# A change to a kernel

A Trainium2 kernel in raw Bass. Each change is traced through the code before it is run; then its result is given, and at the end why.

## The inputs

From the reference program:

~~~python
kernel_name = 'mk_flamingo_gated_d1_seqx_r2_793fd1'
~~~

The reference program's inputs, by name, type and shape:

~~~text
x: float32 [4, 1024, 1024]
ctx_1024: float32 [4, 1024, 512]
g_xattn: float32 [1]
g_ffn: float32 [1]
L0_xattn_in_proj_w: float32 [1024, 512]
L0_xattn_conv_w: float32 [1024, 4]
L0_xattn_conv_b: float32 [1024]
L0_xattn_x_proj_w: float32 [64, 1024]
L0_xattn_dt_proj_w: float32 [1024, 32]
L0_xattn_dt_proj_b: float32 [1024]
L0_xattn_A_log: float32 [1024, 16]
L0_xattn_D: float32 [1024]
L0_ffn_gate_w: float32 [32, 1024]
L0_ffn_gate_bias: float32 [32]
L0_ffn_w1: float32 [32, 1024, 512]
L0_ffn_w2: float32 [32, 512, 1024]
L0_ffn_w3: float32 [32, 1024, 512]
L0_ffn_shared_gate: float32 [1024, 1024]
L0_ffn_shared_up: float32 [1024, 1024]
L0_ffn_shared_down: float32 [1024, 1024]
~~~

## The kernel

This version passes the check below. Parts that the changes do not touch are left out, as marked.

~~~python
from contextlib import ExitStack
import concourse.bass as bass
from concourse import mybir
P = 128
B, L, DM = 4, 1024, 512
DI, NST, DR, DC = 1024, 16, 32, 4
H, F, FS = 1024, 512, 1024
NE, TOPK, NG, TG = 32, 4, 4, 2
CAP = 2 * (2 * 512 * TOPK // NE)
NT = B * L
SCALE, EPS = 2.0, 1e-5
ET = DI // P
KD = DM // P
KH = H // P
# ... lines 15 to 17 left out
HB = 512
NEWTON = 3
# ... lines 20 to 23 left out
TB = 32
NC = L // TB
# ... lines 26 to 33 left out
def after(eng, sem, value):
    if isinstance(value, int):
        if value > 0:
            eng.wait_ge(sem, value)
    else:
        assert value.min_val > 0
        eng.wait_ge(sem, value)
# ... lines 41 to 57 left out
class Steps:
    def __init__(self, eng, sem, per):
        self.eng, self.sem, self.per, self.n, self.turn = eng, sem, per, 0, 0
    def start(self, turn):
        self.turn, self.n = turn, 0
# ... lines 63 to 66 left out
    def then(self, ins, gate=None):
# ... lines 68 to 70 left out
        if gate is not None:
            self.eng.sem_inc(gate, 1)
def inverse_root(st, dve, y, var, tmp):
    st.then(dve.tensor_scalar(tmp[:, 0:1], var, EPS, None, ALU.add))
    st.then(dve.tensor_scalar(tmp[:, 1:2].bitcast(I32), tmp[:, 0:1].bitcast(I32), 1, None, ALU.arith_shift_right))
    st.then(dve.tensor_scalar(y.bitcast(I32), tmp[:, 1:2].bitcast(I32), -1.0, float(0x5F3759DF), ALU.mult, ALU.add))
    for _ in range(NEWTON):
        st.then(dve.scalar_tensor_tensor(out=tmp[:, 1:2], in0=y, scalar=y, in1=tmp[:, 0:1], op0=ALU.mult, op1=ALU.mult))
        st.then(dve.tensor_scalar(tmp[:, 1:2], tmp[:, 1:2], -0.5, 1.5, ALU.mult, ALU.add))
        st.then(dve.tensor_tensor(y, y, tmp[:, 1:2], ALU.mult))
def inverse_roots(st, dve, y, var, tmp):
    st.then(dve.tensor_scalar(tmp[:, 0, :], var, EPS, None, ALU.add))
    st.then(dve.tensor_scalar(tmp[:, 1, :].bitcast(I32), tmp[:, 0, :].bitcast(I32), 1, None, ALU.arith_shift_right))
    st.then(dve.tensor_scalar(y.bitcast(I32), tmp[:, 1, :].bitcast(I32), -1.0, float(0x5F3759DF), ALU.mult, ALU.add))
    for _ in range(NEWTON):
        st.then(dve.tensor_tensor(tmp[:, 1, :], y, y, ALU.mult))
        st.then(dve.tensor_tensor(tmp[:, 1, :], tmp[:, 1, :], tmp[:, 0, :], ALU.mult))
        st.then(dve.tensor_scalar(tmp[:, 1, :], tmp[:, 1, :], -0.5, 1.5, ALU.mult, ALU.add))
        st.then(dve.tensor_tensor(y, y, tmp[:, 1, :], ALU.mult))
def mamba_inputs(nc, io, dr):
# ... lines 91 to 101 stand in the diff
        a_neg = sb("a_neg", [P, ET, NST + 1])
        ident = sb("ident1", [P, P])
# ... lines 104 to 122 stand in the diff
        vT = psV[:].rearrange("p (t c) -> p t c", c=P)
        s_w = sem("p1_weights")
        s_first = sem("p1_first_operands")
        s_w2 = sem("p1_in_proj_rest")
        s_ctx = sem("p1_ctx_loaded")
        s_psx = sem("p1_in_projected")
        s_cv = sem("p1_conv_steps")
        s_conv = sem("p1_conv_done")
# ... lines 131 to 136 stand in the diff
        s_exp = sem("p1_exp_done")
        s_ln = sem("p1_ln_done")
        s_cs = sem("p1_correction_steps")
        s_cor = sem("p1_correction")
        s_lc = sem("p1_log1p")
        s_dl = sem("p1_delta")
        s_du = sem("p1_du")
        s_dutr = sem("p1_du_transposed")
        s_duhi = sem("p1_du_heads")
        s_dulo = sem("p1_du_rests")
        s_dust = [sem(f"p1_du_stored{i}") for i in range(2)]
        s_st = [sem(f"p1_delta_stored{i}") for i in range(SR)]
        s_ust = [sem(f"p1_u_stored{i}") for i in range(2 * ET)]
        s_xs = sem("p1_x_loaded_for_stats")
        s_bn = sem("p1_bn_stats")
        s_fence = sem("p1_dve_gate")
        s_mv = sem("p1_mean_and_variance")
        s_rt = sem("p1_root_steps")
        s_z = sem("p1_z_scales")
        s_xz = [sem(f"p1_xz_loaded{i}") for i in range(2)]
        s_sz = sem("p1_gate")
        s_sztr = sem("p1_gate_transposed")
        s_szev = sem("p1_gate_copied")
        s_szst = sem("p1_gate_stored")
        s_bttr = sem("p1_b_transposed")
        s_bthi = sem("p1_b_heads")
        s_btlo = sem("p1_b_rests")
        s_btst = sem("p1_b_stored")
        s_a = sem("p1_a")
        s_a2 = sem("p1_a2")
        s_ast = sem("p1_a_stored")
        block = ctx.enter_context(nc.Block())
        f32 = lambda ap: ap.bitcast(F32)
        def steps(body):
            for s in range(Q + DUT + 1):
                body(s)
        def on_tile(s, lag, do):
            if 0 <= s - lag < Q:
                do(s - lag)
        def passed(s, lag):
            return min(max(s - lag + 1, 0), Q)
        def batch_at(s, et):
            return s // ET - 1 if s % ET == et and 0 < s // ET <= B else None
        def u_at(q, start=0, size=L):
            return u[:, (q // ET) % 2, q % ET, start:start + size]
        def times_u(eng, q):
# ... lines 183 to 195 stand in the diff
                sp.dma_start(dst, src).then_inc(s_w, 16)
            sp.dma_start(ctxT[:, 0, :, HB:L], ctx_src[0][:, :, HB:L]).then_inc(s_ctx, 16)
            sp.dma_start(w_in[:, :, HB:DI], w_src[:, :, HB:DI]).then_inc(s_w2, 16)
            def x_tile(q):
                return io["x"][q // ET, (q % ET) * P:(q % ET + 1) * P, :]
            def load_stats(q):
                after(sp, s_bn, q)
                sp.dma_start(xs[:], x_tile(q)).then_inc(s_xs, 16)
            def load_z(q):
                after(sp, s_sztr, q - 1)
                sp.dma_start(xz[:, q % 2, :], x_tile(q)).then_inc(s_xz[q % 2], 16)
            def load_ctx(b):
                after(sp, s_psx, (b - 1) * ET)
                sp.dma_start(ctxT[:, b % 2], ctx_src[b]).then_inc(s_ctx, 16)
            def store_u(q):
                sp.wait_ge(s_u, q + 1)
                sp.dma_start(dr["u"][q], u_at(q)).then_inc(s_ust[q % (2 * ET)], 16)
            def store_c(b):
                sp.wait_ge(s_xd, b + 1)
                sp.dma_start(dr["c"][b], xd[DR + NST:DR + 2 * NST, :]).then_inc(s_cst, 16)
            def store_b(b):
                sp.wait_ge(s_bthi, b + 1)
                sp.wait_ge(s_btlo, b + 1)
                for c in range(4):
                    sp.dma_start(dr["bT"][b, c].rearrange("(t p) n -> p t n", p=P), f32(bT[:, c % 2])).then_inc(s_btst, 16)
            def store_delta(q):
                sp.wait_ge(s_dl, q + 1)
                sp.dma_start(dr["dl"][q], rbuf[:, q % SR, :]).then_inc(s_st[q % SR], 16)
            def store_gate(q):
                sp.wait_ge(s_szev, q + 1)
                sp.dma_start(dr["szT"][q], szT[:]).then_inc(s_szst, 16)
            def store_du(q):
                for part, ready in ((0, s_duhi), (1, s_dulo)):
                    sp.wait_ge(ready, q + 1)
                    sp.dma_start(dr["duT"][q, part].rearrange("(t p) e -> p t e", p=P), f32(duT[:, part]))\
                        .then_inc(s_dust[part], 16)
            def step(s):
                on_tile(s, 0, load_stats)
                on_tile(s, DUT, store_du)
                if s % ET == 1 and s // ET + 1 < B:
                    load_ctx(s // ET + 1)
                on_tile(s, XP, store_u)
                on_tile(s, LOG + 1, store_delta)
                b = batch_at(s, 3)
                if b is not None:
                    store_c(b)
                b = batch_at(s, 4)
                if b is not None:
                    store_b(b)
                on_tile(s, ZS - 1, load_z)
                on_tile(s, SZT, store_gate)
# ... lines 247 to 250 left out
            sp.wait_ge(s_cst, 16 * B)
            sp.wait_ge(s_btst, 64 * B)
            for s in s_ust:
                sp.wait_ge(s, 16 * B // 2)
            for s in s_st:
                sp.wait_ge(s, 16 * Q // SR)
            for s in (*s_dust, s_szst):
                sp.wait_ge(s, 16 * Q)
        @block.tensor
        def _(pe):
            pe.wait_ge(s_first, 32)
            def in_proj(q, hb):
                b, et = q // ET, q % ET
                if et == 0 and hb == 0 and b:
                    pe.wait_ge(s_ctx, b * 16 + 16)
                if q == 0 and hb == 1:
                    pe.wait_ge(s_ctx, 16)
                if q == HB // P and hb == 0:
                    pe.wait_ge(s_w2, 16)
                if hb == 0:
                    after(pe, s_conv, q - 1)
                for k in range(KD):
                    mm = pe.matmul(psX[q % 2][:, hb * HB:(hb + 1) * HB], w_in[:, k, et * P:(et + 1) * P],
                                   ctxT[:, b % 2, k, hb * HB:(hb + 1) * HB], start=(k == 0), stop=(k == KD - 1))
                if hb:
                    mm.then_inc(s_psx, 1)
# ... lines 277 to 340 stand in the diff
                after(act, s_btst, b * 64)
                act.activation(bT[:, 0], vT[:, :, 0:NST], ACT.Copy).then_inc(s_bthi, 1)
            def u_silu(q):
# ... lines 344 to 351 stand in the diff
            def gate_copy(q):
                act.wait_ge(s_sztr, q + 1)
                after(act, s_szst, q * 16)
                act.activation(szT[:], vT, ACT.Copy).then_inc(s_szev, 1)
# ... lines 356 to 368 stand in the diff
                    for e in (q - 1, q):
                        act.activation(ebuf[:, e % SR, :], ebuf[:, e % SR, :], ACT.Exp, scale=-1.0).then_inc(s_exp, 1)
                    act.wait_ge(s_exp, q + 1)
                    after(act, s_dl, q - SR + 1)
                    for e in (q - 1, q):
                        act.activation(lbuf[:, e % SR, :], ebuf[:, e % SR, :], ACT.Ln, bias=1.0).then_inc(s_ln, 1)
            def step(s):
                on_tile(s, DUT, du_head)
                on_tile(s, USILU, u_silu)
                on_tile(s, ZS, z_silu)
                b = batch_at(s, 2)
# ... lines 380 to 389 stand in the diff
            cv = Steps(dve, s_cv, DC - 1)
            cs = Steps(dve, s_cs, 1)
            rt = Steps(dve, s_rt, 3 + 4 * NEWTON)
            def gate_stats(q):
                dve.wait_ge(s_xs, q * 16 + 16)
                after(dve, s_mv, q)
                dve.bn_stats(stats[:, 0:6], xs[:, 0:HB])
# ... lines 397 to 413 stand in the diff
                after(dve, s_ust[q % (2 * ET)], (q // (2 * ET)) * 16)
                after(dve, s_du, q - 2 * ET + 1)
                cv.start(q)
                cv.then(dve.tensor_scalar(u_at(q), px[:, :], conv_w[:, et, DC - 1:DC], conv_b[:, et:et + 1],
                                          ALU.mult, ALU.add))
                for k in range(1, DC):
                    ins = dve.scalar_tensor_tensor(out=u_at(q, k, L - k), in0=px[:, 0:L - k],
                                                   scalar=conv_w[:, et, DC - 1 - k:DC - k], in1=u_at(q, k, L - k),
                                                   op0=ALU.mult, op1=ALU.add)
                    if k < DC - 1:
                        cv.then(ins)
                    else:
                        ins.then_inc(s_conv, 1)
                cv.end()
            def correction(q):
                cs.start(q)
                dve.wait_ge(s_exp, q + 1)
                dve.wait_ge(s_ln, q + 1)
                after(dve, s_cor, q)
                cs.then(dve.tensor_scalar(cbuf[:], ebuf[:, q % SR, :], 1.0, 1.0, ALU.add, ALU.subtract))
                dve.tensor_tensor(ebuf[:, q % SR, :], ebuf[:, q % SR, :], cbuf[:], ALU.subtract).then_inc(s_cor, 1)
# ... lines 435 to 441 stand in the diff
                dve.tensor_tensor(bT[:, 1], vT[:, :, 0:NST], f32(bT[:, 0]), ALU.subtract).then_inc(s_btlo, 1)
# ... lines 443 to 457 stand in the diff
            steps(step)
        @block.gpsimd
        def _(pool):
            def delta(q):
                e = q % SR
                pool.wait_ge(s_ln, q + 1)
# ... lines 464 to 469 stand in the diff
            steps(lambda s: on_tile(s, LOG, delta))
def selective_scan(nc, io, dr):
    with ExitStack() as ctx:
        sb = lambda name, shape, dt=F32: ctx.enter_context(nc.sbuf_tensor(name, shape, dt))
        sem = Semaphores(nc, ctx)
        NU = B * ET
        SETS = NU * NST
        PARTS = 4
        CP = NC // PARTS
        HR = 3
        AHEAD, BEHIND = 3, 6
        GATED, ADDED, SKIPPED = 1, 3, 8
        ident = sb("ident2", [P, P])
        skip = sb("skip", [P, P])
        gate = sb("gate2", [P, 1])
        m = sb("m", [P, NST // GN, NC, TB, GN], F32R)
        duT = sb("du_taps", [P, NC, P], F32R)
        c = sb("c", [P, NST, L])
        ad = sb("ad", [P, 2, NST + 1])
        dl = sb("dl", [P, 2, L])
        dbu = sb("dbu", [P, 2, GN, L])
        h = sb("h", [P, HR, L])
        aux = sb("aux", [P, ET, P])
        xl = sb("xl", [P, ET, P])
        da = [ctx.enter_context(nc.psum_tensor(f"da{i}", [P, L], F32)) for i in range(2)]
        psb = ctx.enter_context(nc.psum_tensor("psb", [P, CP, TB, GN], F32))
        psy = ctx.enter_context(nc.psum_tensor("psy", [P, ET, P], F32))
# ... lines 497 to 525 left out
        def _(sp):
# ... lines 527 to 530 left out
            def load_du(i, r):
                after(sp, s_mm, (i - 1) * NST + NST - PARTS + r + 1 if i else 0)
                for k in range(4):
                    sp.dma_start(f32(duT[k * TB:(k + 1) * TB, r * CP:(r + 1) * CP, :]),
                                 dr["duT"][i, k // 2].rearrange("(k p) e -> p k e", p=TB)[:, r * CP:(r + 1) * CP, :])\
                        .then_inc(s_du[r], 16)
            def load_m(b, g):
# ... lines 538 to 541 left out
                src = dr["bT"][b].rearrange("k (c t) n -> k c t n", t=TB)
                for t in range(TB):
                    sp.dma_start(f32(m[t::TB, g, :, t, :]), src[:, :, t, g * GN:(g + 1) * GN]).then_inc(s_m[g], 16)
# ... lines 545 to 547 left out
            def tile_of(ap, b, et):
                return ap[b].rearrange("(t p) (e c) -> e p t c", p=P, c=P)[et]
# ... lines 550 to 555 left out
            def load_x(i):
                after(sp, s_xst, i * 16)
                sp.dma_start(xl[:], tile_of(io["x"], i // ET, i % ET)).then_inc(s_xl, 16)
# ... lines 559 to 576 left out
            for i in range(NU):
                b = i // ET + 1
                turn = i % ET == ET - 1 and b < B
# ... lines 580 to 608 left out
        def _(act):
            act.dma_start(gate[:], io["g_x"].partition_broadcast(P)).then_inc(s_c, 16)
            act.dma_start(ident[:], io["ident"]).then_inc(s_c, 16)
            act.wait_ge(s_c, 32)
            act.activation(gate[:], gate[:], ACT.Tanh).then_inc(s_gate, 1)
            def copy_input(k):
# ... lines 615 to 619 left out
                act.activation(dbu[:, g % 2, :, r * CP * TB:(r + 1) * CP * TB],
                               psb[:].rearrange("p c t n -> p n (c t)"), ACT.Copy).then_inc(s_ev, 1)
            def unit(i, n, k):
# ... lines 623 to 627 left out
                if n == 2:
                    after(act, s_skip, i)
                    act.activation(skip[:], ident[:], ACT.Copy, scale=ad[:, i % 2, NST:NST + 1]).then_inc(s_sk, 1)
# ... lines 631 to 634 left out
        def _(dve):
            for g in (0, 2):
                dve.memset(f32(m[:, g]), 0.0).then_inc(s_zero[g], 1)
            def gate_tile(i):
                dve.wait_ge(s_szl, i * 16 + 16)
                dve.wait_ge(s_ys, i * NST + NST)
                dve.scalar_tensor_tensor(out=aux[:], in0=psy[:], scalar=gate[:, 0:1], in1=aux[:],
                                         op0=ALU.mult, op1=ALU.mult).then_inc(s_gated, 1)
            def unit(i, n, k):
# ... lines 644 to 646 left out
                dve.tensor_tensor_scan(h[:, k % HR, :], da[k % 2][:, :], dbu[:, (k // GN) % 2, k % GN, :], 0.0, ALU.mult,
                                       ALU.add).then_inc(s_scan, 1)
# ... lines 649 to 654 left out
        def _(pool):
            for g in (1, 3):
                pool.memset(f32(m[:, g]), 0.0).then_inc(s_zero[g], 1)
            def add_x(i):
                pool.wait_ge(s_gated, i + 1)
                pool.wait_ge(s_xl, i * 16 + 16)
                pool.tensor_tensor(xl[:], xl[:], aux[:], ALU.add).then_inc(s_x1, 1)
            def unit(i, n, k):
# ... lines 663 to 665 left out
                pool.tensor_tensor(h[:, k % HR, :], h[:, k % HR, :], c[:, n, :], ALU.mult).then_inc(s_hc, 1)
# ... lines 667 to 671 left out
        def _(pe):
            pe.wait_ge(s_c, 32)
            def multiply_b(k):
# ... lines 675 to 680 left out
                for j in range(CP):
                    mm = pe.matmul(psb[:, j], duT[:, r * CP + j, :], m[:, g, r * CP + j], start=True, stop=True)
                mm.then_inc(s_mm, 1)
            def add_state(k):
# ... lines 685 to 688 left out
                for t in range(ET):
                    mm = pe.matmul(psy[:, t, :], h[:, k % HR, t * P:(t + 1) * P], ident[:], is_transpose=True,
                                   start=(n == 0 and t % 4 == 0), stop=(n == NST - 1 and t % 4 == 3))
                mm.then_inc(s_ys, 1)
                if n == SKIPPED:
                    pe.wait_ge(s_sk, i + 1)
                    pe.wait_ge(s_ut, i * 16 + 16)
                    for t in range(ET):
                        mm = pe.matmul(psy[:, t, :], ut[:, t * P:(t + 1) * P], skip[:], start=False, stop=False)
                    mm.then_inc(s_skip, 1)
# ... lines 699 to 703 left out
def shared_pass(nc, io, dr, part, slots, weights, out=None):
    route = part == 0
    with ExitStack() as ctx:
        nm = lambda name: f"{name}_s{part}"
        sb = lambda name, shape, dt=F32: ctx.enter_context(nc.sbuf_tensor(nm(name), shape, dt))
        ps = lambda name, shape: ctx.enter_context(nc.psum_tensor(nm(name), shape, F32))
        named = Semaphores(nc, ctx)
        sem = lambda name: named(nm(name))
        EG = NE // NG
        KF = HB // P
        WN = KH * HB
        raw = sb("raw", [P, 2, WN])
        wsp = sb("wsp", [P, 3, 2, WN], F32R)
        ident = sb("ident", [P, P])
# ... lines 718 to 721 left out
        sg = sb("sg", [P, HB])
        hT = sb("hT", [P, 2, KF, P], F32R)
        ac = sb("ac", [P, 2, H])
        psG, psU = ps("psG", [P, HB]), ps("psU", [P, HB])
        psO, psX, psH = ps("psO", [P, H]), ps("psXT", [P, 2, 4, P]), ps("psH", [P, KF, P])
        if route:
            psR = ps("psR", [P, HB])
# ... lines 729 to 732 left out
            bias = sb("bias", [P, NE])
# ... lines 734 to 739 left out
            stats, mv, root, rstd = sb("stats", [P, 12]), sb("mv", [P, 2]), sb("root", [P, 2]), sb("rstd", [P, 1])
# ... lines 741 to 755 left out
        NC = 8 if route else 2
# ... lines 757 to 783 left out
        if out is not None:
# ... lines 785 to 791 left out
        def _(sp):
            consts = [(gate[:], io["g_f"].partition_broadcast(P)), (ident[:], io["ident"])]
            if route:
                consts += [(tri[:], io["tri"]), (iota[:], io["iota"].partition_broadcast(P)),
                           (lower[:].rearrange("p a b -> p (a b)"), io["lower"].partition_broadcast(P)),
                           (bias[:], io["gate_b"].partition_broadcast(P)), (tok[:], io["tok"]),
                           (gw[:], io["gate_w"].rearrange("(k p) e -> p k e", p=P))]
            for dst, src in consts:
                sp.dma_start(dst, src).then_inc(s_c, 16)
# ... lines 801 to 806 left out
            cols = slice(part * HB, (part + 1) * HB)
            for m, src in enumerate((io["w_sg"][:, cols], io["w_su"][:, cols], io["w_sd"][cols, :])):
                blocks = (KF if m == 2 else KH) // 2
                for half in range(2):
                    if m == 2:
                        sp.wait_ge(s_wlo, half + 1)
                    sp.dma_start(raw[:, m % 2, halves[half]].rearrange("p (k f) -> p k f", k=blocks),
                                 src.rearrange("(h k p) f -> h p k f", h=2, p=P)[half]).then_inc(s_raw[m % 2][half], 16)
# ... lines 815 to 837 left out
        if route:
            @block.gpsimd
            def _(pool):
# ... lines 841 to 846 left out
                def pair(j):
                    for par in range(2):
                        t, first, early, last = split(j, par)
                        if not (isinstance(j, int) and j == 0):
                            pool.wait_ge(s_sct[par], j * 16 * TOPK)
                            pool.tensor_tensor(tok[:, par:par + 1], tok[:, par:par + 1], step[:], ALU.add).then_inc(s_tok, 1)
# ... lines 853 to 881 left out
        def _(pe):
# ... lines 883 to 885 left out
            def x_transpose(t, par, j):
# ... lines 887 to 891 left out
                for k in range(KH):
                    mm = pe.transpose(psX[:, k // 4, k % 4, :], xn[:, par, k * P:(k + 1) * P], ident[:])
                mm.then_inc(s_xtr, 1)
            def product(dst, lhs, rhs, done):
                for n, (l, r) in enumerate(zip(lhs, rhs)):
                    pe.matmul(dst, l[0], r[0], start=(n == 0), stop=False)
                    pe.matmul(dst, l[0], r[1], start=False, stop=False)
                    mm = pe.matmul(dst, l[1], r[0], start=False, stop=(n == len(lhs) - 1))
                if done is not None:
                    mm.then_inc(done, 1)
            def up(dst, m, par, done):
                product(dst[:], [[xT[:, par, c, k, :] for c in range(2)] for k in range(KH)],
                        [[wsp[:, m, c, k * HB:(k + 1) * HB] for c in range(2)] for k in range(KH)], done)
            def down(t):
                pe.wait_ge(s_hlo, t + 1)
                after(pe, s_ac if route else s_half, t)
                for hb in range(H // HB):
                    product(psO[:, hb * HB:(hb + 1) * HB], [[hT[:, c, k, :] for c in range(2)] for k in range(KF)],
                            [[wsp[:, 2, c, k * H + hb * HB:k * H + (hb + 1) * HB] for c in range(2)] for k in range(KF)],
                            s_d if hb else None)
            def pair(j):
                for par in range(2):
# ... lines 914 to 919 left out
                    if route:
                        after(pe, s_posr, t)
                        for k in range(KH):
                            mm = pe.matmul(psR[:, 0:NE], xTf[:, par, k, :], gw[:, k, :], start=(k == 0), stop=(k == KH - 1))
                        mm.then_inc(s_lg, 1)
# ... lines 925 to 942 left out
            def h_transpose(t):
                pe.wait_ge(s_h, t + 1)
                after(pe, s_hlo, t)
                for k in range(KF):
                    mm = pe.transpose(psH[:, k, :], sg[:, k * P:(k + 1) * P], ident[:])
                mm.then_inc(s_htr, 1)
# ... lines 949 to 953 left out
        def _(act):
            act.wait_ge(s_c, 16 * NC)
            act.activation(gate[:], gate[:], ACT.Tanh).then_inc(s_tanh, 1)
            def x_head(t, par):
                act.wait_ge(s_xtr, t + 1)
                after(act, s_u, t - 1)
                for hb in range(2):
                    ks = slice(4 * hb, 4 * hb + 4)
                    act.activation(xT[:, par, 0, ks, :], psX[:, hb], ACT.Copy).then_inc(s_xhi, 1)
                    if route:
                        act.activation(xTf[:, par, ks, :], psX[:, hb], ACT.Copy).then_inc(s_xhi, 1)
# ... lines 965 to 981 left out
            def h_head(t):
                act.wait_ge(s_htr, t + 1)
                after(act, s_d, t)
                act.activation(hT[:, 0], psH[:], ACT.Copy).then_inc(s_hhi, 1)
            def scaled_out(t, j, par):
                act.wait_ge(s_d, t + 1)
                after(act, s_acst[par], j * 16)
                act.activation(ac[:, par, :], psO[:], ACT.Copy, scale=gate[:, 0:1]).then_inc(s_ac, 1)
            x_head(0, 0)
            for m in range(3):
                for half in range(2):
                    act.wait_ge(s_raw[m % 2][half], 16 * (m // 2 + 1))
                    act.activation(wsp[:, m, 0, halves[half]], raw[:, m % 2, halves[half]], ACT.Copy).then_inc(s_whi, 1)
# ... lines 995 to 1002 left out
        def _(dve):
            f32 = lambda ap: ap.bitcast(F32)
            XH = 4 if route else 2
            def x_rest(t, par):
                for hb in range(2):
                    ks = slice(4 * hb, 4 * hb + 4)
                    dve.wait_ge(s_xhi, XH * t + XH // 2 * (hb + 1))
                    dve.tensor_tensor(xT[:, par, 1, ks, :], psX[:, hb], f32(xT[:, par, 0, ks, :]), ALU.subtract)\
                        .then_inc(s_xlo, 1)
            def h_rest(t):
                dve.wait_ge(s_hhi, t + 1)
                dve.tensor_tensor(hT[:, 1], psH[:], f32(hT[:, 0]), ALU.subtract).then_inc(s_hlo, 1)
            def multiply(t):
                dve.wait_ge(s_sg, t + 1)
                dve.wait_ge(s_u, t + 1)
                dve.tensor_tensor(sg[:], sg[:], psU[:], ALU.mult).then_inc(s_h, 1)
            def finish(t, j, par):
                dve.wait_ge(s_acl[par], j * 32 + 32)
                dve.wait_ge(s_y[par], j * 16 * TOPK + 16 * TOPK)
                for k in range(TOPK):
                    if k:
                        dve.wait_ge(s_sum, t * SUMS + k)
                    dve.scalar_tensor_tensor(out=ac[:, par, :], in0=y[:, par, k, :], scalar=weights[:, bass.ds(t * TOPK + k, 1)],
                                             in1=ac[:, par, :], op0=ALU.mult, op1=ALU.add).then_inc(s_sum, 1)
                dve.wait_ge(s_d, t + 1)
                dve.scalar_tensor_tensor(out=x1t[:, par, :], in0=psO[:], scalar=gate[:, 0:1], in1=x1t[:, par, :],
                                         op0=ALU.mult, op1=ALU.add).then_inc(s_half, 1)
                dve.wait_ge(s_half, t + 1)
                dve.wait_ge(s_sum, t * SUMS + TOPK)
                dve.tensor_tensor(ac[:, par, :], ac[:, par, :], x1t[:, par, :], ALU.add).then_inc(s_sum, 1)
# ... lines 1033 to 1037 left out
            def norm(t, j, par):
# ... lines 1039 to 1041 left out
                dve.bn_stats(stats[:, 0:6], xt[:, par, 0:HB])
                ln.then(dve.bn_stats(stats[:, 6:12], xt[:, par, HB:H]), s_fence)
                ln.then(dve.bn_aggr(mv[:], stats[:]))
                inverse_root(ln, dve, rstd[:], mv[:, 1:2], root)
                after(dve, s_xtr, t - 1)
                after(dve, s_xnst[par], j * 16)
                dve.tensor_scalar(xn[:, par, :], xt[:, par, :], mv[:, 0:1], rstd[:], ALU.subtract,
                                  ALU.mult).then_inc(s_xn, 1)
                ln.end()
            def choose(t):
# ... lines 1052 to 1054 left out
                st.then(dve.tensor_scalar(scores[:], th[:], 0.5, 0.5, ALU.mult, ALU.add))
                st.then(dve.tensor_tensor(scf, scores[:], bias[:], ALU.add), s_fence)
# ... lines 1057 to 1059 left out
                st.then(dve.tensor_tensor(gs[:], gm[:, :, 0], gm[:, :, 1], ALU.add))
# ... lines 1061 to 1064 left out
                st.then(dve.tensor_tensor(eq[:], eq[:], lower[:], ALU.mult))
                st.then(dve.tensor_tensor(gt[:], gt[:], eq[:], ALU.add))
                st.then(dve.tensor_reduce(rank[:], gt[:], AX, ALU.add))
                st.then(dve.tensor_scalar(rank[:], rank[:], float(TG), None, ALU.is_lt))
                st.then(dve.tensor_tensor(sc[:], sc[:], rank[:].unsqueeze(2).to_broadcast([P, NG, EG]), ALU.mult), s_fence)
# ... lines 1070 to 1075 left out
                dve.tensor_reduce(mask[:], oh[:].rearrange("p k e -> p e k"), AX, ALU.add).then_inc(s_mask, 1)
                st.then(dve.tensor_tensor(ow[:], oh[:], scores[:].unsqueeze(1).to_broadcast([P, TOPK, NE]), ALU.mult))
                st.then(dve.tensor_reduce(w4[:], ow[:], AX, ALU.add))
                st.then(dve.tensor_reduce(ws[:, 0:1], w4[:], AX, ALU.add))
                st.then(dve.tensor_scalar(ws[:, 0:1], ws[:, 0:1], 1e-20, None, ALU.add))
                st.then(dve.reciprocal(ws[:, 1:2], ws[:, 0:1]))
                st.then(dve.tensor_scalar(w4[:], w4[:], ws[:, 1:2], gate2[:, 0:1], ALU.mult, ALU.mult))
                assert st.n == CHOICE
            def queue(t, j, par):
                st.resume(t, CHOICE)
                dve.wait_ge(s_pos, t + 1)
                dve.tensor_tensor(ow[:], oh[:], psR[:, NE:2 * NE].unsqueeze(1).to_broadcast([P, TOPK, NE]),
                                  ALU.mult).then_inc(s_posr, 1)
                dve.wait_ge(s_mask, t + 1)
                dve.wait_ge(s_posr, t + 1)
                dve.tensor_tensor(run[:], run[:], mask[:], ALU.add).then_inc(s_run, 1)
                dve.wait_ge(s_run, t + 1)
                st.then(dve.tensor_reduce(pos[:], ow[:], AX, ALU.add))
                st.then(dve.tensor_scalar(over[:], pos[:], float(CAP), float(DROPPED), ALU.is_ge, ALU.mult))
                st.then(dve.scalar_tensor_tensor(out=sf[:], in0=idx[:], scalar=float(CAP), in1=pos[:], op0=ALU.mult,
                                                 op1=ALU.add))
                st.then(dve.tensor_tensor(sf[:], sf[:], over[:], ALU.add))
                after(dve, s_sct[par], j * 16 * TOPK)
                dve.tensor_copy(si[:, par, :], sf[:]).then_inc(s_slot, 1)
                dve.scalar_tensor_tensor(out=weights[:, bass.ds(t * TOPK, TOPK)], in0=pos[:], scalar=float(CAP), in1=w4[:],
                                         op0=ALU.is_lt, op1=ALU.mult)
# ... lines 1102 to 1119 left out
            if route:
                dve.wait_ge(s_init, 1)
                dve.tensor_scalar(gate2[:], gate[:], SCALE, None, ALU.mult)
                norm(0, 0, 0)
            x_rest(0, 0)
            for m in range(3):
                for half in range(2):
                    dve.wait_ge(s_whi, 2 * m + half + 1)
                    dve.tensor_tensor(wsp[:, m, 1, halves[half]], raw[:, m % 2, halves[half]],
                                      f32(wsp[:, m, 0, halves[half]]), ALU.subtract).then_inc(s_wlo, 1)
# ... lines 1130 to 1137 left out
def experts(nc, io, dr):
    with ExitStack() as ctx:
        sb = lambda name, shape, dt=F32: ctx.enter_context(nc.sbuf_tensor(name, shape, dt))
        ps = lambda name, shape: ctx.enter_context(nc.psum_tensor(name, shape, F32))
        sem = Semaphores(nc, ctx)
        KF = F // P
# ... lines 1144 to 1147 left out
        ident = sb("ident4", [P, P])
# ... lines 1149 to 1156 left out
        psO = [ps(f"psO4{t}", [P, HB]) for t in range(2)]
# ... lines 1158 to 1181 left out
        def rounds(e):
            last = isinstance(e, int) and e == NE - 1
            kept = [r for r in ROUNDS if r[0] == "h" or not last]
            return [(kind, t, hb, HEAD + e * NR + n, n % 2) for n, (kind, t, hb) in enumerate(kept)]
# ... lines 1186 to 1191 left out
        def _(sp):
# ... lines 1193 to 1195 left out
            def load_matrix(e, j, x, m):
                c = (3 * x + m) % 2
                after(sp, s_wlo, 3 * e + m - 1)
                src = (io["w1"], io["w3"], io["w2"])[m][e]
                sp.dma_start(raw[:, c, :].rearrange("p (k f) -> p k f", k=KF if m == 2 else KH),
                             src.rearrange("(k p) f -> p k f", p=P)).then_inc(s_raw[c], 16)
# ... lines 1202 to 1204 left out
            sp.dma_start(ident[:], io["ident"]).then_inc(s_c, 16)
# ... lines 1206 to 1250 left out
        def _(pe):
            pe.wait_ge(s_c, 16)
            def transpose_round(kind, t, hb, n, bank, e):
# ... lines 1254 to 1258 left out
                src = sg[:, t, :] if kind == "h" else xg[:, t, hb * HB:(hb + 1) * HB]
                for k in range(4):
                    mm = pe.transpose(psT[bank][:, k, :], src[:, k * P:(k + 1) * P], ident[:])
                mm.then_inc(s_tr, 1)
            def product(dst, lhs, rhs, done):
                for n, (l, r) in enumerate(zip(lhs, rhs)):
                    pe.matmul(dst, l[0], r[0], start=(n == 0), stop=False)
                    pe.matmul(dst, l[0], r[1], start=False, stop=False)
                    mm = pe.matmul(dst, l[1], r[0], start=False, stop=(n == len(lhs) - 1))
                mm.then_inc(done, 1)
            def weights_of(x, m, k, c0):
                slot = (3 * x + m) % WR
                width = H if m == 2 else F
                return [wsp[:, slot, part, k * width + c0:k * width + c0 + HB] for part in range(2)]
            def expert(e, j, x):
                for m, dst, done, read in ((0, psG, s_g, s_sg), (1, psU, s_u, s_h)):
                    pe.wait_ge(s_wlo, 3 * e + m + 1)
                    for t in range(TPE):
# ... lines 1277 to 1280 left out
                        product(dst[t][:], [[xT[:, t, part, k, :] for part in range(2)] for k in range(KH)],
                                [weights_of(x, m, k, 0) for k in range(KH)], done)
                for kind, t, hb, n, bank in rounds(e):
                    transpose_round(kind, t, hb, n, bank, e if kind == "h" else e + 1)
                pe.wait_ge(s_wlo, 3 * e + 3)
                rest = {(kind, t): n for kind, t, hb, n, bank in rounds(e)}
                for t in range(TPE):
                    pe.wait_ge(s_tlo, rest["h", t] + 1)
                    for hb in range(2):
                        after(pe, (s_oa, s_ob)[hb], TPE * e + t)
                        product(psO[hb][:], [[hT[:, t, part, k, :] for part in range(2)] for k in range(KF)],
                                [weights_of(x, 2, k, hb * HB) for k in range(KF)], s_d)
# ... lines 1293 to 1295 left out
        def splits(eng, e, step):
            for kind, t, hb, n, bank in rounds(e):
                dst = hT[:, t, :, :, :] if kind == "h" else xT[:, t, :, 4 * hb:4 * hb + 4, :]
                step(kind, t, n, bank, dst, e)
        @block.scalar
        def _(act):
            def head(kind, t, n, bank, dst, e):
# ... lines 1303 to 1305 left out
                elif e is not None:
                    act.wait_ge(s_u, TPE * e + TPE)
                act.activation(dst[:, 0], psT[bank][:], ACT.Copy).then_inc(s_thi, 1)
            def matrix_head(e, j, x, m):
# ... lines 1310 to 1315 left out
                act.activation(wsp[:, slot, 0, :], raw[:, c, :], ACT.Copy).then_inc(s_whi, 1)
            def out_half(e, t):
                act.wait_ge(s_d, 4 * e + 2 * t + 1)
                after(act, s_obst[t], e * 16)
                act.activation(ob[:, t, 0:HB], psO[0][:], ACT.Copy).then_inc(s_oa, 1)
# ... lines 1321 to 1344 left out
        def _(dve):
            def rest(kind, t, n, bank, dst, e):
                dve.wait_ge(s_thi, n + 1)
                dve.tensor_tensor(dst[:, 1], psT[bank][:], f32(dst[:, 0]), ALU.subtract).then_inc(s_tlo, 1)
            def matrix_rest(e, j, x, m):
                c, slot = (3 * x + m) % 2, (3 * x + m) % WR
                dve.wait_ge(s_whi, 3 * e + m + 1)
                dve.tensor_tensor(wsp[:, slot, 1, :], raw[:, c, :], f32(wsp[:, slot, 0, :]), ALU.subtract).then_inc(s_wlo, 1)
            def out_half(e, t):
                dve.wait_ge(s_d, 4 * e + 2 * t + 2)
                after(dve, s_obst[t], e * 16)
                dve.tensor_copy(ob[:, t, HB:H], psO[1][:]).then_inc(s_ob, 1)
            def expert(e, j, x):
# ... lines 1358 to 1362 left out
                for t in range(TPE):
                    dve.wait_ge(s_sg, TPE * e + t + 1)
                    dve.wait_ge(s_u, TPE * e + t + 1)
                    dve.tensor_tensor(sg[:, t, :], sg[:, t, :], psU[t][:], ALU.mult).then_inc(s_h, 1)
# ... lines 1367 to 1376 left out
def program(nc, io, out):
    assert FS == 2 * HB
    dt = lambda name, shape, t=F32: nc.dram_tensor(name, shape, t, kind="Internal").ap()
    dr = {k: dt("scratch_" + k, s) for k, s in dict(
        a=(ET, P, NST + 1), x1=(B, L, H), u=(B * ET, P, L), dl=(B * ET, P, L), szT=(B * ET, P, ET, P),
# ... lines 1382 to 1391 left out
def kernel(x, ctx_1024, g_xattn, g_ffn, L0_xattn_in_proj_w, L0_xattn_conv_w, L0_xattn_conv_b, L0_xattn_x_proj_w,
# ... lines 1393 to 1399 left out
    arrays = dict(
# ... lines 1401 to 1404 left out
        ident=np.eye(P, dtype=np.float32), tri=np.triu(np.ones((P, P), np.float32), 1),
# ... lines 1406 to 1410 left out
    io = {k: nc.dram_tensor("in_" + k, a.shape, mybir.dt.from_np(a.dtype), kind="ExternalInput").ap()
# ... lines 1412 to 1416 left out
~~~

## The check

Each version is built for the chip and then run in the instruction-level simulator with its race detector on. The run must end, and the outputs must be finite and agree with the reference within bounds. A version can fail by a data race, a semaphore race, a deadlock, NaN or inf, wrong values, a read of memory that it has not written, or a refusal by the build. The simulator fills memory that was never written with NaN and refuses most reads of bytes that still belong to an earlier tile.

## Change 1, to the kernel above

~~~diff
--- before.py
+++ after.py
@@ -91,11 +91,11 @@
     with ExitStack() as ctx:
         sb = lambda name, shape, dt=F32: ctx.enter_context(nc.sbuf_tensor(name, shape, dt))
         sem = Semaphores(nc, ctx)
-        Q, SR = B * ET, 4
-        USILU, XP, ZS, SZT, DT, LOG, DUT = 1, 2, ET, ET + 1, ET + 2, ET + 4, ET + 6
+        Q, SR, ZG = B * ET, 4, 4
+        USILU, XP, ZS, SZT, DT, LOG, DUT = 1, 2, ZG, ZG + 1, ET + 2, ET + 4, ET + 6
         w_in = sb("w_in", [P, KD, DI])
         w_x = sb("w_x", [P, ET, DR + 2 * NST])
-        w_dt = sb("w_dt", [DR, DI])
+        w_dts = sb("w_dt_split", [P, DI], F32R)
         conv_w = sb("conv_w", [P, ET, DC])
         conv_b = sb("conv_b", [P, ET])
         dt_b = sb("dt_b", [P, ET])
@@ -104,19 +104,21 @@
         ctxT = sb("ctxT", [P, 2, KD, L])
         u = sb("u", [P, 2, ET, L])
         xd = sb("xd", [DR + 2 * NST, L])
+        xds = sb("xd_split", [P, L], F32R)
         ebuf = sb("ebuf", [P, SR, L])
         rbuf = sb("rbuf", [P, SR, L])
         lbuf = sb("lbuf", [P, SR, L])
         cbuf = sb("cbuf", [P, L])
+        w_dt = cbuf[:, 0:DI]
         xs = sb("xs", [P, L])
         xz = sb("xz", [P, 2, L])
         szT = sb("szT", [P, ET, P])
         duT = sb("duT", [P, 2, ET, P], F32R)
         bT = sb("bT", [P, 2, ET, NST], F32R)
         stats = sb("stats", [P, 12])
-        mv = sb("mv", [P, ET, 2])
-        rstd = sb("rstd", [P, 2, 2, ET])
-        root = sb("root", [P, 2, ET])
+        mv = sb("mv", [P, ZG, 2])
+        rstd = sb("rstd", [P, 2, 2, ZG])
+        root = sb("root", [P, 2, ZG])
         psX = [ctx.enter_context(nc.psum_tensor(f"psX{i}", [P, L], F32)) for i in range(2)]
         psV = ctx.enter_context(nc.psum_tensor("psV", [P, L], F32))
         psD = ctx.enter_context(nc.psum_tensor("psD", [DR + 2 * NST, L], F32))
@@ -131,6 +133,11 @@
         s_u = sem("p1_u_ready")
         s_xp = sem("p1_xproj_done")
         s_xd = sem("p1_xd_ready")
+        s_xdhi = sem("p1_xd_heads")
+        s_xdlo = sem("p1_xd_rests")
+        s_wdhi = sem("p1_dt_weight_heads")
+        s_wdlo = sem("p1_dt_weight_rests")
+        s_relu = sem("p1_relu_done")
         s_cst = sem("p1_c_stored")
         s_dt = sem("p1_step_sizes")
         s_abs = sem("p1_abs_done")
@@ -183,13 +190,20 @@
             eng.wait_ge(s_dl, q + 1)
             eng.tensor_tensor(ebuf[:, q % SR, :], rbuf[:, q % SR, :], u_at(q), ALU.mult).then_inc(s_du, 1)
         tail = lambda q: q >= Q - LOG
+        late = lambda q: q >= Q - ET
+        def du_bank(q):
+            bank = psX[q % 2] if q + DUT >= Q else psV
+            return bank[:].rearrange("p (t c) -> p t c", c=P)
+        def b_before(s):
+            return min(max((s - 4) // ET, 0), B)
         @block.sync
         def _(sp):
             w_src = io["w_in"].rearrange("(k p) e -> p k e", p=P)
             ctx_src = io["ctxT"].rearrange("b (k p) l -> b p k l", p=P)
             sp.dma_start(w_in[:, :, 0:HB], w_src[:, :, 0:HB]).then_inc(s_first, 16)
             sp.dma_start(ctxT[:, 0, :, 0:HB], ctx_src[0][:, :, 0:HB]).then_inc(s_first, 16)
-            for dst, src in ((w_x[:], io["w_x"].rearrange("(t p) k -> p t k", p=P)), (w_dt[:], io["w_dt"]),
+            for dst, src in ((w_x[:], io["w_x"].rearrange("(t p) k -> p t k", p=P)),
+                             *((w_dt[k * DR:(k + 1) * DR], io["w_dt"]) for k in range(P // DR)),
                              (conv_w[:], io["conv_w"].rearrange("(t p) k -> p t k", p=P)),
                              (conv_b[:], io["conv_b"]), (dt_b[:], io["dt_b"]),
                              (a_neg[:], io["a_log_d"].rearrange("(t p) k -> p t k", p=P)), (ident[:], io["ident"])):
@@ -277,64 +291,85 @@
             def dt_proj(q):
                 et = q % ET
                 if et == 0:
-                    pe.wait_ge(s_xd, q // ET + 1)
-                after(pe, s_duhi, passed(q + DT, DUT))
-                after(pe, s_dulo, passed(q + DT, DUT))
+                    pe.wait_ge(s_xdhi, 2 * (q // ET + 1))
+                    pe.wait_ge(s_xdlo, 2 * (q // ET + 1))
+                if q == 0:
+                    pe.wait_ge(s_wdlo, 2)
+                after(pe, s_duhi, min(passed(q + DT, DUT), Q - DUT))
+                after(pe, s_dulo, min(passed(q + DT, DUT), Q - DUT))
                 after(pe, s_szev, passed(q + DT - 1, SZT))
+                after(pe, s_abs, q)
+                after(pe, s_relu, q - (Q - ET))
                 for hb in range(2):
-                    mm = pe.matmul(psV[:, hb * HB:(hb + 1) * HB], w_dt[:, et * P:(et + 1) * P],
-                                   xd[0:DR, hb * HB:(hb + 1) * HB], start=True, stop=True)
+                    mm = pe.matmul(psV[:, hb * HB:(hb + 1) * HB], w_dts[:, et * P:(et + 1) * P],
+                                   xds[:, hb * HB:(hb + 1) * HB], start=True, stop=True)
                 mm.then_inc(s_dt, 1)
             def x_proj(q):
                 pe.wait_ge(s_u, q + 1)
                 if q % ET == 0:
                     after(pe, s_xd, q // ET)
+                    after(pe, s_xdlo, 2 * (q // ET))
                 for hb in range(2):
                     mm = pe.matmul(psD[:, hb * HB:(hb + 1) * HB], w_x[:, q % ET, :], u_at(q, hb * HB, HB),
                                    start=(q % ET == 0), stop=(q % ET == ET - 1))
                 mm.then_inc(s_xp, 1)
             def gate_transpose(q):
                 pe.wait_ge(s_sz, q + 1)
+                after(pe, s_szev, q)
                 after(pe, s_abs, passed(q + SZT, DT))
-                after(pe, s_bthi, (q + SZT - 3) // ET)
-                after(pe, s_btlo, (q + SZT - 3) // ET)
+                after(pe, s_relu, passed(q + SZT, DT) - (Q - ET))
+                after(pe, s_bthi, b_before(q + SZT))
+                after(pe, s_btlo, b_before(q + SZT))
                 for t in range(ET):
                     mm = pe.transpose(vT[:, t, :], xz[:, q % 2, t * P:(t + 1) * P], ident[:])
                 mm.then_inc(s_sztr, 1)
             def b_transpose(b):
                 pe.wait_ge(s_xd, b + 1)
+                after(pe, s_szev, passed((b + 1) * ET + 3, SZT))
                 after(pe, s_abs, passed((b + 1) * ET + 3, DT))
+                after(pe, s_relu, passed((b + 1) * ET + 3, DT) - (Q - ET))
                 for t in range(ET):
                     mm = pe.transpose(vT[:, t, 0:NST], xd[DR:DR + NST, t * P:(t + 1) * P], ident[DR:DR + NST, DR:DR + NST])
                 mm.then_inc(s_bttr, 1)
             def du_transpose(q):
                 pe.wait_ge(s_du, q + 1)
-                after(pe, s_szev, passed(q + DUT - 1, SZT))
-                after(pe, s_abs, passed(q + DUT - 1, DT))
+                if q + DUT < Q:
+                    after(pe, s_szev, passed(q + DUT - 1, SZT))
+                    after(pe, s_abs, passed(q + DUT - 1, DT))
+                    after(pe, s_bthi, b_before(q + DUT))
+                    after(pe, s_btlo, b_before(q + DUT))
+                else:
+                    pe.wait_ge(s_conv, Q)
+                    pe.wait_ge(s_duhi, q - 1)
+                    pe.wait_ge(s_dulo, q - 1)
                 for t in range(ET):
-                    mm = pe.transpose(vT[:, t, :], ebuf[:, q % SR, t * P:(t + 1) * P], ident[:])
+                    mm = pe.transpose(du_bank(q)[:, t, :], ebuf[:, q % SR, t * P:(t + 1) * P], ident[:])
                 mm.then_inc(s_dutr, 1)
             def step(s):
                 if s == 1:
-                    pe.wait_ge(s_w, 16 * 7)
+                    pe.wait_ge(s_w, 16 * 10)
                 on_tile(s, DUT, du_transpose)
                 on_tile(s, 0, lambda q: in_proj(q, 0))
                 on_tile(s, DT, dt_proj)
                 on_tile(s, 0, lambda q: in_proj(q, 1))
+                on_tile(s, SZT, gate_transpose)
+                on_tile(s, XP, x_proj)
                 b = batch_at(s, 3)
                 if b is not None:
                     b_transpose(b)
-                on_tile(s, SZT, gate_transpose)
-                on_tile(s, XP, x_proj)
             steps(step)
         @block.scalar
         def _(act):
-            act.wait_ge(s_w, 16 * 7)
+            act.wait_ge(s_w, 16 * 10)
+            act.activation(w_dts[:], w_dt, ACT.Copy).then_inc(s_wdhi, 1)
             act.activation(a_neg[:, :, 0:NST], a_neg[:, :, 0:NST], ACT.Exp).then_inc(s_a, 1)
             def low_rank(b):
                 act.wait_ge(s_xp, b * ET + ET)
                 after(act, s_cst, b * 16)
                 after(act, s_bttr, b)
+                after(act, s_dt, b * ET)
+                for k in range(2):
+                    act.activation(xds[k * DR:(k + 1) * DR, :], psD[0:DR, :], ACT.Copy).then_inc(s_xdhi, 1)
                 act.activation(xd[:, :], psD[:, :], ACT.Copy).then_inc(s_xd, 1)
             def b_head(b):
                 act.wait_ge(s_bttr, b + 1)
@@ -344,8 +379,8 @@
                 act.wait_ge(s_conv, q + 1)
                 act.activation(u_at(q), u_at(q), ACT.Silu).then_inc(s_u, 1)
             def z_silu(q):
-                et, par = q % ET, (q // ET) % 2
-                act.wait_ge(s_z, q // ET + 1)
+                et, par = q % ZG, (q // ZG) % 2
+                act.wait_ge(s_z, q // ZG + 1)
                 act.wait_ge(s_xz[q % 2], (q // 2) * 16 + 16)
                 act.activation(xz[:, q % 2, :], xz[:, q % 2, :], ACT.Silu, bias=rstd[:, par, 1, et:et + 1],
                                scale=rstd[:, par, 0, et:et + 1]).then_inc(s_sz, 1)
@@ -356,13 +391,14 @@
             def du_head(q):
                 act.wait_ge(s_dutr, q + 1)
                 after(act, s_dust[0], q * 16)
-                act.activation(duT[:, 0], vT, ACT.Copy).then_inc(s_duhi, 1)
+                act.activation(duT[:, 0], du_bank(q), ACT.Copy).then_inc(s_duhi, 1)
             def softplus(q):
                 et = q % ET
                 act.wait_ge(s_dt, q + 1)
                 after(act, s_st[q % SR], (q // SR) * 16)
                 after(act, s_dutr, q - SR + 1)
-                act.activation(rbuf[:, q % SR, :], psV[:, :], ACT.Relu, bias=dt_b[:, et:et + 1])
+                if not late(q):
+                    act.activation(rbuf[:, q % SR, :], psV[:, :], ACT.Relu, bias=dt_b[:, et:et + 1])
                 act.activation(ebuf[:, q % SR, :], psV[:, :], ACT.Abs, bias=dt_b[:, et:et + 1]).then_inc(s_abs, 1)
                 if q % 2:
                     act.wait_ge(s_abs, q + 1)
@@ -380,10 +416,10 @@
                 if b is not None:
                     low_rank(b)
                 on_tile(s, DT, softplus)
+                on_tile(s, SZT, gate_copy)
                 b = batch_at(s, 3)
                 if b is not None:
                     b_head(b)
-                on_tile(s, SZT, gate_copy)
             steps(step)
         @block.vector
         def _(dve):
@@ -397,17 +433,17 @@
                 dve.bn_stats(stats[:, 6:12], xs[:, HB:L]).then_inc(s_bn, 1)
                 dve.wait_ge(s_bn, q + 1)
                 dve.sem_inc(s_fence, 1)
-                if q % ET == 0:
-                    after(dve, s_z, q // ET)
-                dve.bn_aggr(mv[:, q % ET, :], stats[:, :]).then_inc(s_mv, 1)
-            def gate_scales(b):
-                rt.start(b)
-                dve.wait_ge(s_mv, b * ET + ET)
-                after(dve, s_sz, (b - 1) * ET)
-                inverse_roots(rt, dve, rstd[:, b % 2, 0, :], mv[:, :, 1], root)
+                if q % ZG == 0:
+                    after(dve, s_z, q // ZG)
+                dve.bn_aggr(mv[:, q % ZG, :], stats[:, :]).then_inc(s_mv, 1)
+            def gate_scales(g):
+                rt.start(g)
+                dve.wait_ge(s_mv, g * ZG + ZG)
+                after(dve, s_sz, (g - 1) * ZG)
+                inverse_roots(rt, dve, rstd[:, g % 2, 0, :], mv[:, :, 1], root)
                 rt.end()
-                dve.scalar_tensor_tensor(out=rstd[:, b % 2, 1, :], in0=mv[:, :, 0], scalar=-1.0,
-                                         in1=rstd[:, b % 2, 0, :], op0=ALU.mult, op1=ALU.mult).then_inc(s_z, 1)
+                dve.scalar_tensor_tensor(out=rstd[:, g % 2, 1, :], in0=mv[:, :, 0], scalar=-1.0,
+                                         in1=rstd[:, g % 2, 0, :], op0=ALU.mult, op1=ALU.mult).then_inc(s_z, 1)
             def convolve(q):
                 et, px = q % ET, psX[q % 2]
                 dve.wait_ge(s_psx, q + 1)
@@ -435,7 +471,17 @@
             def du_rest(q):
                 dve.wait_ge(s_duhi, q + 1)
                 after(dve, s_dust[1], q * 16)
-                dve.tensor_tensor(duT[:, 1], vT, f32(duT[:, 0]), ALU.subtract).then_inc(s_dulo, 1)
+                dve.tensor_tensor(duT[:, 1], du_bank(q), f32(duT[:, 0]), ALU.subtract).then_inc(s_dulo, 1)
+            def relu(q):
+                dve.wait_ge(s_dt, q + 1)
+                after(dve, s_st[q % SR], (q // SR) * 16)
+                dve.tensor_scalar(rbuf[:, q % SR, :], psV[:, :], dt_b[:, q % ET:q % ET + 1], 0.0, ALU.add,
+                                  ALU.max).then_inc(s_relu, 1)
+            def xd_rest(b):
+                dve.wait_ge(s_xd, b + 1)
+                for k in range(2):
+                    dve.tensor_tensor(xds[(2 + k) * DR:(3 + k) * DR, :], psD[0:DR, :], f32(xds[0:DR, :]),
+                                      ALU.subtract).then_inc(s_xdlo, 1)
             def b_rest(b):
                 dve.wait_ge(s_bthi, b + 1)
                 after(dve, s_btst, b * 64)
@@ -443,15 +489,23 @@
             def step(s):
                 on_tile(s, DUT, du_rest)
                 on_tile(s, 0, gate_stats)
-                if s % ET == ET - 1 and s < Q:
-                    gate_scales(s // ET)
+                if s % ZG == ZG - 1 and s < Q:
+                    gate_scales(s // ZG)
                 if s == 0:
                     dve.wait_ge(s_a, 1)
                     dve.tensor_scalar(a_neg[:, :, 0:NST], a_neg[:, :, 0:NST], -1.0, None, ALU.mult).then_inc(s_a2, 1)
-                    dve.wait_ge(s_w, 16 * 7)
+                    dve.wait_ge(s_w, 16 * 10)
+                    dve.wait_ge(s_wdhi, 1)
+                    for k in (1, 3):
+                        dve.tensor_tensor(w_dts[k * DR:(k + 1) * DR], w_dt[k * DR:(k + 1) * DR],
+                                          f32(w_dts[k * DR:(k + 1) * DR]), ALU.subtract).then_inc(s_wdlo, 1)
+                b = batch_at(s, 2)
+                if b is not None:
+                    xd_rest(b)
                 on_tile(s, LOG, correction)
                 on_tile(s, LOG + 1, lambda q: times_u(dve, q) if tail(q) else None)
                 on_tile(s, 0, convolve)
+                on_tile(s, DT, lambda q: relu(q) if late(q) else None)
                 b = batch_at(s, 3)
                 if b is not None:
                     b_rest(b)
@@ -464,6 +518,7 @@
                 pool.wait_ge(s_cor, q + 1)
                 pool.tensor_tensor(lbuf[:, e, :], lbuf[:, e, :], ebuf[:, e, :], ALU.add).then_inc(s_lc, 1)
                 pool.wait_ge(s_lc, q + 1)
+                after(pool, s_relu, q + 1 - (Q - ET))
                 pool.tensor_tensor(rbuf[:, e, :], rbuf[:, e, :], lbuf[:, e, :], ALU.add).then_inc(s_dl, 1)
                 if not tail(q):
                     times_u(pool, q)
~~~

### Trace

1. Hunks in order.
- Constants: ZG=4, so ZS=4 and SZT=5 (were 8, 9); DT=10, LOG=12, DUT=14 stay. `w_dt` becomes `w_dts` [P, DI] F32R.
- New `xds`; `w_dt` aliases `cbuf`; mv, rstd, root shrink to ZG.
- Five new semaphores.
- `late`, `du_bank`, `b_before`; four `w_dt` loads on s_w.
- PE: split dt_proj, changed psV waits, du_transpose moved to psX for late tiles, `b_transpose` moved to the end of the step.
- ACT: `w_dts` heads, xds heads, no Relu for late tiles, gate_copy before b_head.
- DVE: groups of four for the gate scales; `relu`, `xd_rest`, `w_dts` rests.
- Pool: delta waits s_relu.

2. Does phase 1 still fit? Bytes per partition: w_in 16384, w_x 2048, w_dts 4096, conv_w, conv_b and dt_b 192, a_neg 544, ident 512, ctxT 32768, u 65536, xd 4096, xds 4096, ebuf, rbuf and lbuf 49152, cbuf 4096, xs 4096, xz 8192, szT 4096, duT 8192, bT 1024, stats 48, mv 32, rstd 64, root 32. The sum is 209296. The Trainium skill's SBUF page gives about 208 KiB usable, so about 3,500 bytes remain.

3. Weight load. The s_w list now has w_x, four w_dt, conv_w, conv_b, dt_b, a_neg and ident: ten DMAs, and the three printed waits ask for 160. ACT copies all 128 partitions to `w_dts`; DVE waits `s_wdhi, 1` and replaces blocks 1 and 3 by rests. The blocks are hi, lo, hi, lo, and xds has hi, hi, lo, lo, so all four cross products appear. PE waits `s_wdlo, 2` at q=0. The first write of `cbuf` is correction(0), which waits s_exp; that follows s_dt and hence s_wdlo. The alias is ordered.

4. xds reuse. low_rank(b) waits `s_dt, b * ET`, so the previous batch's dt_proj reads are finished before the heads are rewritten. xd_rest waits `s_xd, b+1`, issued after both head copies on ACT, a strict FIFO queue. x_proj(8) waits s_xdlo 2 before overwriting psD. All quadrants are whole (partitions 0, 32, 64, 96), and each DVE op has at most one PSUM tensor. At s=10 low_rank(0) needs s_xp 8, given at s=9, and DVE runs xd_rest(0) before convolve(10); no cycle.

5. Gate scales. gate_scales(0) runs at s=3 after bn_aggr 0..3; z_silu(0) at s=4 waits s_z 1. bn_aggr(4) waits s_z 1, and gate_scales(2) waits s_sz 4 before rewriting parity 0. The last group is 7 at s=31. Closed by `after(dve, s_sz, (g - 1) * ZG)`.

6. psV ownership, first trips. PE order in a step is du_transpose, in_proj half 0, dt_proj, in_proj half 1, gate_transpose, x_proj, b_transpose. At s=10, dt_proj(0) waits s_szev passed(9,5)=5, and gate_transpose(5) waits s_abs passed(10,10)=1. Both are covered.

7. s=11: dt_proj(1), gate_transpose(6), then `batch_at(11, 3)` = 0, so b_transpose(0) waits s_xd 1, s_szev passed(11,5)=7 and s_abs 2. gate_copy(6) comes before b_head on ACT, so no cycle arises. It writes `vT[:, t, 0:NST]` in all eight 128-column blocks, hence in both banks of psV. Readers are b_head(0), waiting s_bttr 1, then b_rest(0), waiting s_bthi 1.

8. Who writes psV next, and does it wait for those readers? At s=12 du_transpose has q=-2 and is skipped. in_proj(12, 0) goes to psX and waits `s_conv, 11`; that is convolve(10), while b_rest(0) follows convolve(11) on DVE, so this gives nothing. dt_proj(2) then waits: et is 2, so no xd waits; s_duhi and s_dulo 0; s_szev passed(11,5)=7; s_abs 2; s_relu negative. None names s_bthi or s_btlo. szev 7 comes from gate_copy(6), which on ACT is before b_head(0); abs 2 comes from softplus(1), earlier still.

9. So dt_proj(2) writes `psV[:, hb * HB:(hb + 1) * HB]`, all 1024 columns, with no order after b_head(0) or b_rest(0), which read the same banks. Before the change b_transpose came ahead of gate_transpose, whose bthi and btlo counts were `(q + SZT - 3) // ET`, and the next dt_proj stood behind those waits on the PE queue. Now gate_transpose at s=12 uses b_before(12)=1, but it comes after dt_proj(2). The protection arrives too late.

10. Other batches. b=1: b_transpose at s=19, then du_transpose(6) at s=20 waits b_before(20)=2 on both semaphores before dt_proj(10). Covered, likewise b=2 at s=27 and 28. b=3: b_transpose at s=35, and du_transpose(22) at s=36 takes the else branch (q + DUT = 36), with no bthi wait. dt_proj(26) waits s_duhi and s_dulo 18, s_szev 31, s_abs 26, s_relu 2. relu(25) precedes b_rest(3) on DVE and softplus(25) precedes b_head(3) on ACT. The same hole again.

11. Late tiles, q from 24: DVE `relu(q)` and ACT Abs both start on `s_dt, q+1` and read both banks of psV with nothing between them. The Trainium skill's PSUM page says a ScalarE read and a VectorE read of one bank and quadrant at once collide. Whether the race detector reports two reads is not shown; this is a second, weaker fault. rbuf reuse there is ordered: du_rest(q-4) earlier in the same DVE step implies times_u(q-4) finished, and delta waits `s_relu, q + 1 - (Q - ET)`.

12. du_bank(q) on psX from q=18: PE waits s_conv 32, and s_duhi and s_dulo q-1, which frees the bank of q-2. dt_proj's cap of Q-DUT=18 matches the last psV user, q=17.

13. Weighing. No build refusal or cycle turned up. The earliest fault is the unordered write by dt_proj(2) over psV while b_head(0) and b_rest(0) may read it; the order is missing on every schedule, and a race detector should report it. Wrong values in bT could follow, but the race is expected first.

Verdict before the run: it fails with a data race (chance of passing: 4 in 100).

### Result

The version failed with a data race.

~~~text
PsumBankConflict: PSUM bank conflict (core 0): Activation READ(psV) and the earlier PE WRITE(psV) both use PSUM bank 4, partitions 0-31, and nothing orders them: the earlier instruction is PE instruction #189 and engine Activation is only synchronized with PE instructions through #184.
Prior Instruction I-820 :  PE Matmult wait:S[p1_abs_done]>=2 out=[dt.float32@psV_set:[[1024, 128], [1, 512]]] in=[dt.float32r@xd_split_set:[[1024, 128], [1, 512]], dt.float32r@w_dt_split_set+256:[[1024, 128], [1, 128]]] start_tensor_calc=True stop_tensor_calc=True tile_size=(128, 128) tile_position=(0, 0) 
Current Instruction I-2106 : ACT Activation wait:S[p1_b_transposed]>=1 out=[dt.float32r@bT_set:[[256, 128], [1, 128]]] in=[dt.float32@psV_set:[[1024, 128], [128, 8], [1, 16]], 0, 1, 0] func=ActivationFunctionType.Copy  update:S[p1_b_heads]++1
~~~

## Trying a fix

Steps 8 to 10 found it: PE #189 is `dt_proj(2)`, waiting `p1_abs_done` 2; ACT's read is `b_head(0)`, ordered only through PE #184. `dt_proj` must own the `s_bthi` and `s_btlo` waits, covering tile 26 too. Step 11's unordered `relu` and Abs reads need `s_abs`.

~~~diff
--- before.py
+++ after.py
@@ -296,4 +296,6 @@
                 if q == 0:
                     pe.wait_ge(s_wdlo, 2)
+                after(pe, s_bthi, b_before(q + DT))
+                after(pe, s_btlo, b_before(q + DT))
                 after(pe, s_duhi, min(passed(q + DT, DUT), Q - DUT))
                 after(pe, s_dulo, min(passed(q + DT, DUT), Q - DUT))
@@ -475,4 +477,5 @@
             def relu(q):
                 dve.wait_ge(s_dt, q + 1)
+                dve.wait_ge(s_abs, q + 1)
                 after(dve, s_st[q % SR], (q // SR) * 16)
                 dve.tensor_scalar(rbuf[:, q % SR, :], psV[:, :], dt_b[:, q % ET:q % ET + 1], 0.0, ALU.add,
~~~

`b_before(12)` is 1 and `b_before(36)` is 4, so `dt_proj(2)` and `dt_proj(26)` wait for both readers of the step before. Those readers need no later PE work. `softplus(q)` raises `s_abs` without needing `relu(q)`, so the added DVE wait should close no cycle. No space is added. A fault in left-out lines or in the late psX path could still show, but a pass is likely. Chance of passing: 84 in 100.

The patched version failed with a data race.

~~~text
RaceCondition: Single-core race (core 0)
WRITE(duT) without proper synchronization with prior op READ(duT) which is DVE instruction #423, but this WRITE is only synchronized with DVE instructions through #422.
Prior Instruction I-3702 : DVE TensorTensor wait:S[p1_du_stored1]>=288 out=[dt.float32r@duT_set+1024:[[2048, 128], [1, 1024]]] in=[dt.float32@psX0_set:[[1024, 128], [1, 1024]], dt.float32@duT_set:[[2048, 128], [1, 1024]]] op=AluOpType.subtract  update:S[p1_du_rests]++1
Current Instruction I-2583 : ACT Activation wait:S[p1_du_stored0]>=304 out=[dt.float32r@duT_set:[[2048, 128], [1, 1024]]] in=[dt.float32@psX1_set:[[1024, 128], [1, 1024]], 0, 1, 0] func=ActivationFunctionType.Copy  update:S[p1_du_heads]++1
~~~

### A second try, on top of the first

The psV bank conflict no longer shows; it hid another fault. ACT's write of `duT` waits `p1_du_stored0` 304, 16 × 19, so it is `du_head(19)`. DVE #423 waits `p1_du_stored1` 288, 16 × 18, so it is `du_rest(18)`, reading `f32(duT[:, 0])`. With one psV bank, transpose 19 had to follow `du_rest(18)`. From tile 18 `du_bank` alternates psX banks, and the change's `pe.wait_ge(s_dulo, q - 1)` gives only 18 rests at q = 19, tiles 0 to 17: DVE #422. The store of part 0 waits only for `s_duhi`. The head copy must itself wait for q rests. Raising the PE count would also serve but, at tile 19, would give up the second bank. Later tiles to 31 share the slip and this cure; `bT` and `xds` are ordered.

~~~diff
--- before.py
+++ after.py
@@ -394,4 +394,5 @@
                 act.wait_ge(s_dutr, q + 1)
                 after(act, s_dust[0], q * 16)
+                after(act, s_dulo, q)
                 act.activation(duT[:, 0], du_bank(q), ACT.Copy).then_inc(s_duhi, 1)
             def softplus(q):
~~~

At q = 19 the new wait asks `s_dulo` for 19, which counts `du_rest(18)`, the named reader. That rest opens DVE's previous step and needs only `du_head(18)` and an earlier store, so no cycle closes. For tiles below 18 the count is already implied. Space is unchanged. The remaining risk is a further hidden fault in the tail, where `relu`, the psX banks and the stores meet, or in left-out lines; a pass is likely. Chance of passing: 85 in 100.

The patched version passed the check.

The last run passes; no chip ran it. The patch cures the reported faults, but no run tests the `relu` wait alone; it puts the late DVE read of psV after ACT's `Abs`, and a wait for `s_relu` in `softplus` could order the two the other way round. Where the second try says "one psV bank" or "second bank", read a whole PSUM tensor: psV and each psX tensor span two banks. "Later tiles to 31 share the slip" is false: from tile 20 `times_u` runs on DVE behind the preceding `du_rest`. `#422` is no `du_rest`: `du_rest(17)` opens step 31, and `s_conv` likely carries that order.

## Why change 1 failed

A TensorE write and a ScalarE read of one bank and quadrant need an order; the skill's PSUM page gives such a pair as `PSUM_COLLISION`, with mostly wrong data for the reader. On a chip the kernel can go wrong when the two overlap; no chip run was made. Before the change b_transpose preceded gate_transpose, whose `s_bthi` and `s_btlo` waits stood ahead of the next dt_proj on the PE queue.

The second fault is a write after a read in SBUF: `du_head(q)` may rewrite `duT[:, 0]` only after `du_rest(q - 1)` has read it. Before the change, dt_proj(22) waited for `s_dulo` 19 ahead of du_transpose(19) on the PE queue. The change caps that count at `Q - DUT`, 18. For this tile `s_du` comes from Pool, so it brings no order after that rest.

The trace in hindsight. The verdict of the trace was right: a data race. Steps 8 and 9 decided it, with dt_proj(2) against b_head(0). The first run settles that b_head(0) is unordered with that write. It does not name b_rest(0), or the batch 3 case of step 10 with dt_proj(26); that case follows from the code (not run on its own), and the new waits, with b_before(36)=4, close it.

Another fault, in step 11, is ACT `Abs` beside DVE `relu(q)` on psV for q from 24. The failing version has it in the code, but its run stopped earlier and does not show it. Step 11 calls it weaker; that does not hold, since on a chip two such reads collide too. The patched version does not have it: `dve.wait_ge(s_abs, q + 1)` orders the two reads.

The trace missed the fault that the second run reports. Step 12 checks only the bank that `du_transpose` rewrites, not `duT`. The gap is at q=19 alone. For q=18 the PE wait for `s_conv` 32 follows `du_rest(17)`, and from q=20 `s_du` comes from DVE after the preceding rest. The patched version orders every tile with `after(act, s_dulo, q)`.

To carry over. When a change moves the producer of a shared PSUM tensor to the end of an engine's step, find the next instruction that writes those banks and check that its own waits, or earlier ones on that queue, cover every reader of the moved producer, in the first batch and in the last. When a change gives a stage a second PSUM tensor or caps a wait, check also the SBUF buffers whose reuse that wait had ordered.
